# A change to a kernel

A Trainium2 kernel in raw Bass. Each change is traced through the code before it is run; then its result is given, and at the end why.

## The inputs

From the reference program:

~~~python
kernel_name = 'mk_dlrm_tower_d1_rec_r8_2b71e3'
~~~

The reference program's inputs, by name, type and shape:

~~~text
r_dense_features: float32 [2048, 128]
ids: int32 [2048, 26]
tbl_0: float32 [1000, 128]
tbl_1: float32 [1000, 128]
tbl_2: float32 [125000, 128]
tbl_3: float32 [1250, 128]
tbl_4: float32 [1000, 128]
tbl_5: float32 [12500, 128]
tbl_6: float32 [12500, 128]
tbl_7: float32 [12500, 128]
tbl_8: float32 [1000, 128]
tbl_9: float32 [1000, 128]
tbl_10: float32 [1000, 128]
tbl_11: float32 [12500, 128]
tbl_12: float32 [1000, 128]
tbl_13: float32 [1250, 128]
tbl_14: float32 [12500, 128]
tbl_15: float32 [12500, 128]
tbl_16: float32 [1000, 128]
tbl_17: float32 [1250, 128]
tbl_18: float32 [12500, 128]
tbl_19: float32 [1000, 128]
tbl_20: float32 [12500, 128]
tbl_21: float32 [1000, 128]
tbl_22: float32 [12500, 128]
tbl_23: float32 [1250, 128]
tbl_24: float32 [1000, 128]
tbl_25: float32 [1000, 128]
W_top1: float32 [607, 512]
b_top1: float32 [512]
W_top2: float32 [512, 256]
b_top2: float32 [256]
W_top3: float32 [256, 1]
~~~

## The kernel

This version passes the check below.

~~~python
import concourse.bass as bass
from concourse import mybir
from concourse.alu_op_type import AluOpType as ALU
from contextlib import ExitStack
B, F, D = 2048, 26, 128
ROWS = [1000, 1000, 125000, 1250, 1000, 12500, 12500, 12500, 1000, 1000, 1000, 12500, 1000,
        1250, 12500, 12500, 1000, 1250, 12500, 1000, 12500, 1000, 12500, 1250, 1000, 1000]
N1, N2 = 512, 256
P = 128
NF = F + 1
SMALL = min(ROWS)
ONEHOT = [f for f in range(F) if ROWS[f] == SMALL][:8]
GATHERED = [f for f in range(F) if f not in ONEHOT]
NO, NG = len(ONEHOT), len(GATHERED)
CH = 256
TILES = CH // P
NCH = B // CH
Q = 4
NI = NF - 1
QS = CH // Q
UNITS = -(-NG // 2)
UNIT = [GATHERED[2 * u:2 * u + 2] for u in range(UNITS)]
RPP = 8
TP = SMALL // RPP
FS = 32
GPU = 8
GUNITS = QS // GPU
NJ = NF - 1
PAIRS = NF * (NF - 1) // 2
ZC = -(-PAIRS // P)
IDS = [(0, 1), (1, 4), (4, NO)]
ROWS_IN_DOTS = {1: 0, 4: 1, 7: 2}
ROWS_IN_LOOKUPS = {u: u + 3 for u in range(UNITS - 3)}
ROWS_AT_START = [{3: 0, 4: 1, 5: 2, 6: 3, 7: 4}, {1: 5, 3: 6, 6: 7, 7: 8}]
LAYER2_AT, LAYER3_AT = 4, 6
DENSE_AT = 2
MLP_IN_LAST_DOTS = {5: 0, 7: 1}
WEIGHT_DMAS = ZC + 6
DMA = 16
def pair_runs():
    row, runs = 0, []
    for i in range(NF - 1):
        j = i
        while j < NJ:
            block, p0 = divmod(row, P)
            m = min(NJ - j, P - p0)
            runs.append((i, j, m, block, p0))
            row += m
            j += m
    return runs
RUNS = pair_runs()
Z_DMAS = len(RUNS) + 1
def dlrm_tower(nc, dense_t, idx, pair_idx, ids_t, tables, w1, b1, w2, b2, w3, y):
    fp32, fp32r, i32 = mybir.dt.float32, mybir.dt.float32r, mybir.dt.int32
    ACT = mybir.ActivationFunctionType
    dots_dram = nc.dram_tensor("dots_scratch", (2, NI, NJ, CH), fp32, kind="Internal").ap()
    dots_last = nc.dram_tensor("dots_last_scratch", (NI * NJ, CH), fp32, kind="Internal").ap()
    ctx = ExitStack()
    with ctx:
        def sb(name, shape, dt):
            return ctx.enter_context(nc.sbuf_tensor(name, shape, dt))
        def ps(name, shape, dt):
            return ctx.enter_context(nc.psum_tensor(name, shape, dt))
        def sem(name):
            return ctx.enter_context(nc.semaphore(name))
        feat = sb("feat", [P, 2, QS, Q, FS], fp32)
        table_hi = sb("table_hi", [P, NO, RPP * D], fp32r)
        table_lo = sb("table_lo", [P, NO, RPP * D], fp32r)
        onehot = sb("onehot", [P, 2, RPP, CH], fp32r)
        ids_bc = sb("ids_bc", [P, NO, CH], i32)
        rows = sb("rows", [P, UNITS, 2, TILES, D], fp32)
        dense_sb = sb("dense_sb", [P, CH], fp32)
        pair_idx_sb = sb("pair_idx_sb", [P, ZC], i32)
        idx_sb = sb("idx_sb", [P, 2, NG * TILES], i32)
        dots = sb("dots", [P, 2, NJ * QS], fp32)
        zt = sb("zt", [P, ZC + 1, CH], fp32)
        w1_sb = sb("w1_sb", [P, ZC + 1, N1], fp32)
        w2_sb = sb("w2_sb", [P, N1 // P, N2], fp32)
        w3_sb = sb("w3_sb", [P, N2 // P], fp32)
        b1_sb = sb("b1_sb", [P, N1 // P], fp32)
        b2_sb = sb("b2_sb", [P, N2 // P], fp32)
        h1 = sb("h1", [P, N1 // P, CH], fp32)
        h2 = sb("h2", [P, N2 // P, CH], fp32)
        y_sb = sb("y_sb", [P, B // P], fp32)
        row_i = sb("row_i", [P, 1], i32)
        row_f = sb("row_f", [P, 1], fp32)
        ident = sb("ident", [P, P], fp32)
        ids_local = ids_bc[:].bitcast(fp32)
        diag = h1[:, 2, 0:P].bitcast(i32)
        w1_dense2 = h1[:, 0:2, :].rearrange("p a b -> p (a b)")
        feat1 = feat[:, 1].rearrange("p g q f -> p (g q f)")
        def raw_table(u):
            if u == 0:
                return dots[:, 0, 0:RPP * D]
            return feat1[:, (u - 1) * RPP * D:u * RPP * D]
        tr_ps = ps("tr_ps", [P, 2, CH], fp32)
        oh_ps = ps("oh_ps", [P, 512], fp32)
        dot_ps = ps("dot_ps", [P, 2, 2, 512], fp32)
        mlp_ps = ps("mlp_ps", [P, 2, 512], fp32)
        idx_loaded = [sem(f"idx_loaded{p}") for p in range(2)]
        ids_loaded = [sem(f"ids_loaded{j}") for j in range(len(IDS))]
        rows_loaded = [sem(f"rows_loaded{u}") for u in range(UNITS)]
        dense_loaded = sem("dense_loaded")
        table_loaded = [sem(f"table_loaded{u}") for u in range(NO)]
        pair_idx_loaded = sem("pair_idx_loaded")
        pairs_gathered = sem("pairs_gathered")
        last_stored = sem("last_stored")
        dense_out = sem("dense_out")
        weights_loaded = sem("weights_loaded")
        slot_free = sem("slot_free")
        pads_zeroed = sem("pads_zeroed")
        pads0_zeroed = sem("pads0_zeroed")
        iotas_made = sem("iotas_made")
        ids_shifted = sem("ids_shifted")
        row_f_made = sem("row_f_made")
        ident_made = sem("ident_made")
        hi_made = sem("hi_made")
        lo_made = sem("lo_made")
        w1_summed = sem("w1_summed")
        onehot_made = sem("onehot_made")
        transposed = sem("transposed")
        transposed_out = sem("transposed_out")
        looked_up = sem("looked_up")
        looked_up_out = sem("looked_up_out")
        dots_done = sem("dots_done")
        dots_out_act = sem("dots_out_act")
        dots_out_dve = sem("dots_out_dve")
        dots_stored = sem("dots_stored")
        z_loaded = sem("z_loaded")
        l1_done = sem("l1_done")
        h1_made = sem("h1_made")
        l2_done = sem("l2_done")
        h2_made = sem("h2_made")
        l3_done = sem("l3_done")
        y_made = sem("y_made")
        y_stored = sem("y_stored")
        def chunk(h, par):
            return 2 * h + par
        def feat_view(par, f0, nf, step):
            v = feat[:, par].rearrange("p g q f -> p f q g")
            return v[:, f0:f0 + step * (nf - 1) + 1:step]
        def dot_copy(par, v, q):
            p = slice(32 * q, 32 * q + NI)
            dst = dots[p, par, :].rearrange("p (j g) -> p g j", j=NJ)[:, v * GPU:(v + 1) * GPU, :]
            src = dot_ps[p, v % 2, :, 0:GPU // 2 * Q * NJ].rearrange("p k (g q j) -> p k g q j", q=Q, j=NJ)
            return dst.rearrange("p (k g) j -> p k g j", k=2), src[:, :, :, q, :]
        block = ctx.enter_context(nc.Block())
        @block.sync
        def _(sp):
            def load_idx(h, par):
                sp.dma_start(idx_sb[:, par, :], idx[bass.ds(chunk(h, par), 1)].rearrange("a p x -> (a p) x")
                             ).then_inc(idx_loaded[par], DMA)
            def load_ids(h, par, j):
                a, b = IDS[j]
                src = ids_t[bass.ds(chunk(h, par), 1), a:b, :].rearrange("a f b -> a (f b)")
                sp.dma_start(ids_bc[:, a:b, :].rearrange("p f b -> p (f b)"),
                             src.broadcast_to([P, (b - a) * CH])).then_inc(ids_loaded[j], DMA)
            def load_dense(h, par):
                sp.dma_start(dense_sb[:], dense_t[bass.ds(chunk(h, par), 1)].rearrange("a p b -> (a p) b")
                             ).then_inc(dense_loaded, DMA)
            def load_table(u):
                raw = raw_table(u)
                src = tables[ONEHOT[u]].rearrange("(r c) d -> r (c d)", c=RPP)
                sp.dma_start(raw[0:120], src[0:120]).then_inc(table_loaded[u], DMA)
                sp.dma_start(raw[120:TP], src[120:TP]).then_inc(table_loaded[u], DMA)
            def next_dense(h, par):
                sp.wait_ge(dense_out, chunk(h, par) + 1)
                load_dense(*((h, 1) if par == 0 else (h + 1, 0)))
            def next_ids(h, par):
                for j in range(len(IDS)):
                    sp.wait_ge(onehot_made, (chunk(h, par) + 1) * NO + IDS[j][1])
                    load_ids(h + 1, par, j)
            def next_idx(h, par):
                sp.wait_ge(transposed, (chunk(h, par) + 1) * UNITS)
                load_idx(h + 1, par)
            def make_z(h, par, last=False):
                n = chunk(h, par)
                sp.wait_ge(dots_out_act, GUNITS * (n + 1))
                sp.wait_ge(dots_out_dve, GUNITS * (n + 1))
                dst = dots_last.rearrange("(i j) b -> i j b", j=NJ) if last else dots_dram[par]
                stored = last_stored if last else dots_stored
                for q in range(Q):
                    sp.dma_start(dst[:, :, q * QS:(q + 1) * QS],
                                 dots[32 * q:32 * q + NI, par, :].rearrange("p (j g) -> p j g", j=NJ)
                                 ).then_inc(stored, DMA)
                if not (isinstance(n, int) and n == 0):
                    sp.wait_ge(l1_done, N1 // P * n)
                sp.dma_start(zt[:, ZC, :], dense_t[bass.ds(n, 1)].rearrange("a p b -> (a p) b")
                             ).then_inc(z_loaded, DMA)
                if last:
                    return
                sp.wait_ge(dots_stored, Q * DMA * (n + 1))
                for i, j, m, block, p0 in RUNS:
                    sp.dma_start(zt[p0:p0 + m, block, :], dots_dram[par, i, j:j + m, :]).then_inc(z_loaded, DMA)
            load_idx(0, 0)
            load_ids(0, 0, 0)
            load_table(0)
            sp.wait_ge(pads_zeroed, 1)
            load_table(1)
            load_ids(0, 0, 1)
            for u in range(2, 5):
                load_table(u)
            load_ids(0, 0, 2)
            for u in range(5, NO):
                load_table(u)
            load_dense(0, 0)
            load_idx(0, 1)
            for j in range(len(IDS)):
                sp.wait_ge(onehot_made, IDS[j][1])
                load_ids(0, 1, j)
            for c in range(ZC):
                m = min(P, PAIRS - c * P)
                sp.dma_start(w1_sb[0:m, c, :], w1[D + c * P:D + c * P + m, :]).then_inc(weights_loaded, DMA)
            sp.dma_start(w1_sb[:, ZC, :], w1[0:D, :]).then_inc(weights_loaded, DMA)
            sp.wait_ge(ident_made, 1)
            sp.dma_start(w1_dense2, w1[D + PAIRS:, :]).then_inc(weights_loaded, DMA)
            sp.dma_start(w2_sb[:], w2.rearrange("(c p) n -> p c n", p=P)).then_inc(weights_loaded, DMA)
            sp.dma_start(w3_sb[:], w3).then_inc(weights_loaded, DMA)
            sp.dma_start(b1_sb[:], b1).then_inc(weights_loaded, DMA)
            sp.dma_start(b2_sb[:], b2).then_inc(weights_loaded, DMA)
            sp.dma_start(pair_idx_sb[:], pair_idx).then_inc(pair_idx_loaded, DMA)
            next_dense(0, 0)
            next_ids(0, 0)
            next_idx(0, 0)
            make_z(0, 0)
            next_dense(0, 1)
            next_ids(0, 1)
            next_idx(0, 1)
            with sp.Fori(1, NCH // 2 - 1) as h:
                make_z(h - 1, 1)
                next_dense(h, 0)
                next_ids(h, 0)
                next_idx(h, 0)
                make_z(h, 0)
                next_dense(h, 1)
                next_ids(h, 1)
                next_idx(h, 1)
            last = NCH // 2 - 1
            make_z(last - 1, 1)
            next_dense(last, 0)
            make_z(last, 0)
            make_z(last, 1, last=True)
            sp.wait_ge(y_made, NCH)
            sp.dma_start(y, y_sb[:]).then_inc(y_stored, DMA)
            sp.wait_ge(y_stored, DMA)
        @block.gpsimd
        def _(pool):
            nc.gpsimd.iota(row_i[:], [[1, 1]], base=0, channel_multiplier=RPP)
            nc.gpsimd.iota(diag, [[1, P]], base=0, channel_multiplier=-1).then_inc(iotas_made, 1)
            def gathers(h, par):
                pool.wait_ge(idx_loaded[par], DMA * (h + 1))
                pool.sem_inc(slot_free, 1)
                for u in range(UNITS):
                    if not (isinstance(h, int) and h == 0 and par == 0):
                        pool.wait_ge(transposed, (chunk(h, par) - 1) * UNITS + u + 1)
                        pool.sem_inc(slot_free, 1)
                    for k in range(len(UNIT[u])):
                        g = 2 * u + k
                        for t in range(TILES):
                            nc.gpsimd.indirect_dma_start(
                                rows[:, u, k, t, :], None, tables[GATHERED[g]],
                                bass.IndirectOffsetOnAxis(
                                    ap=idx_sb[:, par, g * TILES + t:g * TILES + t + 1], axis=0),
                            ).then_inc(rows_loaded[u], DMA)
            gathers(0, 0)
            gathers(0, 1)
            with pool.Fori(1, NCH // 2) as h:
                gathers(h, 0)
                gathers(h, 1)
            pool.wait_ge(pair_idx_loaded, DMA)
            pool.wait_ge(l1_done, N1 // P * (NCH - 1))
            pool.wait_ge(last_stored, Q * DMA)
            for c in range(ZC):
                m = min(P, PAIRS - c * P)
                nc.gpsimd.indirect_dma_start(
                    zt[0:m, c, :], None, dots_last,
                    bass.IndirectOffsetOnAxis(ap=pair_idx_sb[0:m, c:c + 1], axis=0)).then_inc(pairs_gathered, DMA)
        @block.scalar
        def _(act):
            def split_hi(u):
                act.wait_ge(table_loaded[u], 2 * DMA)
                nc.scalar.activation(table_hi[0:TP, u, :], raw_table(u)[0:TP], ACT.Copy).then_inc(hi_made, 1)
            def dense_to_feat(h, par):
                act.wait_ge(dense_loaded, DMA * (chunk(h, par) + 1))
                nc.scalar.activation(feat_view(par, 0, 1, 1)[:, 0],
                                     dense_sb[:].rearrange("p (q g) -> p q g", q=Q),
                                     ACT.Copy).then_inc(dense_out, 1)
            def transposed_to_feat(h, par, u):
                act.wait_ge(transposed, chunk(h, par) * UNITS + u + 1)
                m, step = len(UNIT[u]), UNIT[u][-1] - UNIT[u][0]
                nc.scalar.activation(feat_view(par, UNIT[u][0] + 1, m, max(step, 1)),
                                     tr_ps[:, 0:m].rearrange("p f (q g) -> p f q g", q=Q),
                                     ACT.Copy).then_inc(transposed_out, 1)
            def looked_up_to_feat(h, par, u):
                act.wait_ge(looked_up, chunk(h, par) * NO + u + 1)
                nc.scalar.activation(feat_view(par, ONEHOT[u] + 1, 1, 1)[:, 0],
                                     oh_ps[:, 0:CH].rearrange("p (q g) -> p q g", q=Q),
                                     ACT.Copy).then_inc(looked_up_out, 1)
            def dots_to_sbuf(h, par, v):
                act.wait_ge(dots_done, chunk(h, par) * GUNITS + v + 1)
                for q in range(Q // 2):
                    last = nc.scalar.activation(*dot_copy(par, v, q), ACT.Copy)
                last.then_inc(dots_out_act, 1)
            def relu1(h, par, x):
                act.wait_ge(l1_done, chunk(h, par) * (N1 // P) + x + 1)
                nc.scalar.activation(h1[:, x, :], mlp_ps[:, x % 2, 0:CH], ACT.Relu,
                                     bias=b1_sb[:, x:x + 1]).then_inc(h1_made, 1)
            def relu2(h, par, x):
                act.wait_ge(l2_done, chunk(h, par) * (N2 // P) + x + 1)
                nc.scalar.activation(h2[:, x, :], mlp_ps[:, x, 0:CH], ACT.Relu,
                                     bias=b2_sb[:, x:x + 1]).then_inc(h2_made, 1)
            def output(h, par):
                n = chunk(h, par)
                act.wait_ge(l3_done, n + 1)
                nc.scalar.activation(y_sb[:, bass.ds(n * TILES, TILES)], mlp_ps[:, 0, 0:TILES],
                                     ACT.Copy).then_inc(y_made, 1)
            def mlp_step(h, par, u):
                if u < N1 // P:
                    relu1(h, par, u)
                if u == LAYER2_AT:
                    for x in range(N2 // P):
                        relu2(h, par, x)
                if u == LAYER3_AT:
                    output(h, par)
            def slot(h, par, dot=None, look=None, mlp=None):
                for v in range(GUNITS):
                    if dot:
                        dots_to_sbuf(*dot, v)
                    if v in ROWS_IN_DOTS:
                        transposed_to_feat(h, par, ROWS_IN_DOTS[v])
                for u in range(NO):
                    if look:
                        looked_up_to_feat(*look, u)
                    if mlp:
                        mlp_step(*mlp, u)
                    if u in ROWS_IN_LOOKUPS:
                        transposed_to_feat(h, par, ROWS_IN_LOOKUPS[u])
                    if u == DENSE_AT:
                        dense_to_feat(h, par)
            for u in range(2):
                split_hi(u)
            for par in range(2):
                for u in range(NO):
                    if par == 0 and u + 2 < NO:
                        split_hi(u + 2)
                    looked_up_to_feat(0, par, u)
                    if u in ROWS_AT_START[par]:
                        transposed_to_feat(0, 0, ROWS_AT_START[par][u])
                if par == 0:
                    dense_to_feat(0, 0)
            slot(0, 1, dot=(0, 0), look=(1, 0))
            act.wait_ge(weights_loaded, WEIGHT_DMAS * DMA)
            act.wait_ge(w1_summed, 1)
            with act.Fori(1, NCH // 2 - 1) as h:
                slot(h, 0, dot=(h - 1, 1), look=(h, 1), mlp=(h - 1, 0))
                slot(h, 1, dot=(h, 0), look=(h + 1, 0), mlp=(h - 1, 1))
            last = NCH // 2 - 1
            slot(last, 0, dot=(last - 1, 1), look=(last, 1), mlp=(last - 1, 0))
            for v in range(GUNITS):
                dots_to_sbuf(last, 0, v)
                if v in ROWS_IN_DOTS:
                    transposed_to_feat(last, 1, ROWS_IN_DOTS[v])
            for u in range(NO):
                mlp_step(last - 1, 1, u)
                if u == DENSE_AT:
                    dense_to_feat(last, 1)
                if u in ROWS_IN_LOOKUPS:
                    transposed_to_feat(last, 1, ROWS_IN_LOOKUPS[u])
            for v in range(GUNITS):
                dots_to_sbuf(last, 1, v)
                if v in MLP_IN_LAST_DOTS:
                    mlp_step(last, 0, MLP_IN_LAST_DOTS[v])
            for u in range(len(MLP_IN_LAST_DOTS), NO):
                mlp_step(last, 0, u)
            for u in range(NO):
                mlp_step(last, 1, u)
        @block.vector
        def _(dve):
            nc.vector.memset(feat[:, 1, :, :, NF:FS], 0.0).then_inc(pads_zeroed, 1)
            nc.vector.memset(feat[:, 0, :, :, NF:FS], 0.0).then_inc(pads0_zeroed, 1)
            dve.wait_ge(iotas_made, 1)
            nc.vector.tensor_copy(row_f[:], row_i[:]).then_inc(row_f_made, 1)
            nc.vector.tensor_scalar(ident[:], diag, 0.0, None, ALU.is_equal).then_inc(ident_made, 1)
            dve.wait_ge(row_f_made, 1)
            def split_lo(u):
                dve.wait_ge(hi_made, u + 1)
                nc.vector.tensor_tensor(table_lo[0:TP, u, :], raw_table(u)[0:TP],
                                        table_hi[0:TP, u, :].bitcast(fp32), ALU.subtract).then_inc(lo_made, 1)
            def shift_ids(h, par, j):
                a, b = IDS[j]
                dve.wait_ge(ids_loaded[j], DMA * (chunk(h, par) + 1))
                nc.vector.tensor_scalar(ids_local[:, a:b, :], ids_bc[:, a:b, :], row_f[:, 0:1], None,
                                        ALU.subtract).then_inc(ids_shifted, 1)
                dve.wait_ge(ids_shifted, chunk(h, par) * len(IDS) + j + 1)
            def make_onehot(h, par, u, c0=0, c1=RPP):
                n = chunk(h, par)
                if c0 == 0 and u in [a for a, b in IDS]:
                    shift_ids(h, par, [a for a, b in IDS].index(u))
                if c0 == 0 and not (isinstance(n, int) and n == 0 and u < 2):
                    dve.wait_ge(looked_up, n * NO + u - 1)
                for c in range(c0, c1):
                    last = nc.vector.tensor_scalar(onehot[0:TP, (NO * par + u) % 2, c, :],
                                                   ids_local[0:TP, u, :], float(c), None, ALU.is_equal)
                if c1 == RPP:
                    last.then_inc(onehot_made, 1)
            def dots_to_sbuf(h, par, v):
                dve.wait_ge(dots_done, chunk(h, par) * GUNITS + v + 1)
                for q in range(Q // 2, Q):
                    last = nc.vector.tensor_copy(*dot_copy(par, v, q))
                last.then_inc(dots_out_dve, 1)
            def slot(dot=None, look=None):
                for v in range(GUNITS):
                    if dot:
                        dots_to_sbuf(*dot, v)
                    if look and v >= GUNITS - 4:
                        u, half = divmod(v - (GUNITS - 4), 2)
                        make_onehot(*look, u, half * RPP // 2, (half + 1) * RPP // 2)
                if look:
                    for u in range(2, NO):
                        make_onehot(*look, u)
            for u in range(NO):
                make_onehot(0, 0, u)
                split_lo(u)
            for u in range(NO):
                make_onehot(0, 1, u)
            dve.wait_ge(weights_loaded, WEIGHT_DMAS * DMA)
            nc.vector.tensor_tensor(w1_sb[:, ZC, :], w1_sb[:, ZC, :], w1_dense2, ALU.add).then_inc(w1_summed, 1)
            slot(dot=(0, 0), look=(1, 0))
            with dve.Fori(1, NCH // 2 - 1) as h:
                slot(dot=(h - 1, 1), look=(h, 1))
                slot(dot=(h, 0), look=(h + 1, 0))
            last = NCH // 2 - 1
            slot(dot=(last - 1, 1), look=(last, 1))
            slot(dot=(last, 0))
            slot(dot=(last, 1))
        @block.tensor
        def _(pe):
            def is_first(h, par, u=0):
                return isinstance(h, int) and h == 0 and par == 0 and u == 0
            def transposes(h, par, u):
                pe.wait_ge(rows_loaded[u], DMA * len(UNIT[u]) * TILES * (chunk(h, par) + 1))
                if not is_first(h, par, u):
                    pe.wait_ge(transposed_out, chunk(h, par) * UNITS + u)
                for k in range(len(UNIT[u])):
                    for t in range(TILES):
                        last = nc.tensor.transpose(tr_ps[:, k, t * P:(t + 1) * P], rows[:, u, k, t, :], ident[:])
                last.then_inc(transposed, 1)
            def lookup(h, par, u):
                n = chunk(h, par)
                if isinstance(n, int) and n == 0:
                    pe.wait_ge(hi_made, u + 1)
                pe.wait_ge(onehot_made, n * NO + u + 1)
                if not is_first(h, par, u):
                    pe.wait_ge(looked_up_out, n * NO + u)
                for part in (table_hi, table_lo):
                    if part is table_lo and isinstance(n, int) and n == 0:
                        pe.wait_ge(lo_made, u + 1)
                    for c in range(RPP):
                        last = nc.tensor.matmul(oh_ps[:, 0:CH], part[0:TP, u, c * D:(c + 1) * D],
                                                onehot[0:TP, (NO * par + u) % 2, c, :],
                                                start=(part is table_hi and c == 0),
                                                stop=(part is table_lo and c == RPP - 1))
                last.then_inc(looked_up, 1)
            def dot_products(h, par, v):
                n = chunk(h, par)
                if v == 0:
                    pe.wait_ge(transposed_out, UNITS * (n + 1))
                    pe.wait_ge(looked_up_out, NO * (n + 1))
                    pe.wait_ge(dense_out, n + 1)
                if not (isinstance(n, int) and n == 0 and v < 2):
                    pe.wait_ge(dots_out_act, n * GUNITS + v - 1)
                    pe.wait_ge(dots_out_dve, n * GUNITS + v - 1)
                for k in range(2):
                    for gi in range(GPU // 2):
                        g = v * GPU + k * (GPU // 2) + gi
                        last = nc.tensor.matmul(dot_ps[0:FS * (Q - 1) + NI, v % 2, k, gi * Q * NJ:(gi + 1) * Q * NJ],
                                                feat[:, par, g].rearrange("p q f -> p (q f)")[:, 0:FS * (Q - 1) + NI],
                                                feat[:, par, g, :, 1:NF],
                                                start=True, stop=True)
                last.then_inc(dots_done, 1)
            def layer1(h, par, x, last_chunk=False):
                n = chunk(h, par)
                first = isinstance(n, int) and n == 0
                if x == 0:
                    pe.wait_ge(z_loaded, DMA * (Z_DMAS * n + (1 if last_chunk else Z_DMAS)))
                    if last_chunk:
                        pe.wait_ge(pairs_gathered, DMA * ZC)
                    if not first:
                        pe.wait_ge(y_made, n)
                if x == 1 and not first:
                    pe.wait_ge(h2_made, n * (N2 // P))
                if x >= 2:
                    pe.wait_ge(h1_made, n * (N1 // P) + x - 1)
                for c in range(ZC + 1):
                    m = PAIRS - c * P if c == ZC - 1 else P
                    last = nc.tensor.matmul(mlp_ps[:, x % 2, 0:CH], w1_sb[0:m, c, x * P:(x + 1) * P],
                                            zt[0:m, c, :], start=(c == 0), stop=(c == ZC))
                last.then_inc(l1_done, 1)
            def layer2(h, par):
                n = chunk(h, par)
                for x in range(N2 // P):
                    for c in range(N1 // P):
                        if x == 0 and c in (0, N1 // P - 1):
                            pe.wait_ge(h1_made, (N1 // P) * (n + 1) - (c == 0))
                        last = nc.tensor.matmul(mlp_ps[:, x, 0:CH], w2_sb[:, c, x * P:(x + 1) * P],
                                                h1[:, c, :], start=(c == 0), stop=(c == N1 // P - 1))
                    last.then_inc(l2_done, 1)
            def layer3(h, par):
                pe.wait_ge(h2_made, (N2 // P) * (chunk(h, par) + 1))
                for t in range(TILES):
                    for c in range(N2 // P):
                        last = nc.tensor.matmul(mlp_ps[:, 0, t:t + 1], h2[:, c, t * P:(t + 1) * P],
                                                w3_sb[:, c:c + 1], start=(c == 0), stop=(c == N2 // P - 1))
                last.then_inc(l3_done, 1)
            def mlp_step(h, par, u, last_chunk=False):
                if u < N1 // P:
                    layer1(h, par, u, last_chunk)
                if u == LAYER2_AT:
                    layer2(h, par)
                if u == LAYER3_AT:
                    layer3(h, par)
            def slot(h, par, dot=None, look=None, mlp=None):
                for v in range(GUNITS):
                    if dot:
                        dot_products(*dot, v)
                    if v in ROWS_IN_DOTS:
                        transposes(h, par, ROWS_IN_DOTS[v])
                for u in range(NO):
                    if look:
                        lookup(*look, u)
                    if mlp:
                        mlp_step(*mlp, u)
                    if u in ROWS_IN_LOOKUPS:
                        transposes(h, par, ROWS_IN_LOOKUPS[u])
            for par in range(2):
                for u in range(NO):
                    lookup(0, par, u)
                    if par == 0 and u == 0:
                        pe.wait_ge(ident_made, 1)
                    if u in ROWS_AT_START[par]:
                        transposes(0, 0, ROWS_AT_START[par][u])
            pe.wait_ge(pads0_zeroed, 1)
            slot(0, 1, dot=(0, 0), look=(1, 0))
            pe.wait_ge(weights_loaded, WEIGHT_DMAS * DMA)
            pe.wait_ge(w1_summed, 1)
            with pe.Fori(1, NCH // 2 - 1) as h:
                slot(h, 0, dot=(h - 1, 1), look=(h, 1), mlp=(h - 1, 0))
                slot(h, 1, dot=(h, 0), look=(h + 1, 0), mlp=(h - 1, 1))
            last = NCH // 2 - 1
            slot(last, 0, dot=(last - 1, 1), look=(last, 1), mlp=(last - 1, 0))
            for v in range(GUNITS):
                dot_products(last, 0, v)
                if v in ROWS_IN_DOTS:
                    transposes(last, 1, ROWS_IN_DOTS[v])
            for u in range(NO):
                mlp_step(last - 1, 1, u)
                if u in ROWS_IN_LOOKUPS:
                    transposes(last, 1, ROWS_IN_LOOKUPS[u])
            for v in range(GUNITS):
                dot_products(last, 1, v)
                if v in MLP_IN_LAST_DOTS:
                    mlp_step(last, 0, MLP_IN_LAST_DOTS[v])
            for u in range(len(MLP_IN_LAST_DOTS), NO):
                mlp_step(last, 0, u)
            for u in range(NO):
                mlp_step(last, 1, u, last_chunk=True)
def kernel(**inputs):
    import numpy as np
    import concourse.bacc as bacc
    from concourse.bass_utils import run_bass_kernel_spmd
    nc = bacc.Bacc("TRN2", target_bir_lowering=False, num_devices=1)
    ids = np.ascontiguousarray(inputs["ids"])
    dense = np.asarray(inputs["r_dense_features"])
    pair_idx = np.zeros((P, ZC), np.int32)
    for i, j, m, block, p0 in RUNS:
        pair_idx[p0:p0 + m, block] = i * NJ + j + np.arange(m)
    arrays = {
        "dense_t": dense.reshape(NCH, CH, D).transpose(0, 2, 1),
        "idx": ids[:, GATHERED].reshape(NCH, TILES, P, NG).transpose(0, 2, 3, 1).reshape(NCH, P, NG * TILES),
        "pair_idx": pair_idx,
        "ids_t": ids[:, ONEHOT].reshape(NCH, CH, NO).transpose(0, 2, 1),
    }
    for f in range(F):
        arrays[f"tbl_{f}"] = inputs[f"tbl_{f}"]
    arrays["W_top1"], arrays["W_top2"] = inputs["W_top1"], inputs["W_top2"]
    for name in ("b_top1", "b_top2", "W_top3"):
        arrays[name] = np.asarray(inputs[name]).reshape(-1, P).T
    arrays = {name: np.ascontiguousarray(a) for name, a in arrays.items()}
    aps = {name: nc.dram_tensor(name + "_dram", a.shape, mybir.dt.from_np(a.dtype), kind="ExternalInput").ap()
           for name, a in arrays.items()}
    y = nc.dram_tensor("y_dram", (P, B // P), mybir.dt.float32, kind="ExternalOutput").ap()
    dlrm_tower(nc, aps["dense_t"], aps["idx"], aps["pair_idx"], aps["ids_t"], [aps[f"tbl_{f}"] for f in range(F)],
               aps["W_top1"], aps["b_top1"], aps["W_top2"], aps["b_top2"], aps["W_top3"], y)
    r = run_bass_kernel_spmd(nc, [{name + "_dram": a for name, a in arrays.items()}], core_ids=[0])
    return r.results[0]["y_dram"].T.reshape(B, 1)
~~~

## The check

Each version is built for the chip and then run in the instruction-level simulator with its race detector on. The run must end, and the outputs must be finite and agree with the reference within bounds. A version can fail by a data race, a semaphore race, a deadlock, NaN or inf, wrong values, a read of memory that it has not written, or a refusal by the build. The simulator fills memory that was never written with NaN and refuses most reads of bytes that still belong to an earlier tile.

## Change 1, to the kernel above

~~~diff
--- before.py
+++ after.py
@@ -9,17 +9,22 @@
 P = 128
 NF = F + 1
 SMALL = min(ROWS)
-ONEHOT = [f for f in range(F) if ROWS[f] == SMALL][:8]
-GATHERED = [f for f in range(F) if f not in ONEHOT]
-NO, NG = len(ONEHOT), len(GATHERED)
+LOOKUPS = (7, 8)
+NO = max(LOOKUPS)
+ONEHOT = [f for f in range(F) if ROWS[f] == SMALL][:NO]
+GATHERED = [[f for f in range(F) if f not in ONEHOT[:k]] for k in LOOKUPS]
 CH = 256
 TILES = CH // P
 NCH = B // CH
 Q = 4
 NI = NF - 1
 QS = CH // Q
-UNITS = -(-NG // 2)
-UNIT = [GATHERED[2 * u:2 * u + 2] for u in range(UNITS)]
+UNITS = -(-max(len(fs) for fs in GATHERED) // 2)
+NR = 2 * UNITS - 1
+def units(fs):
+    pairs = len(fs) - UNITS
+    return [fs[2 * u:2 * u + 2] for u in range(pairs)] + [[f] for f in fs[2 * pairs:]]
+UNIT = [units(fs) for fs in GATHERED]
 RPP = 8
 TP = SMALL // RPP
 FS = 32
@@ -28,15 +33,19 @@
 NJ = NF - 1
 PAIRS = NF * (NF - 1) // 2
 ZC = -(-PAIRS // P)
-IDS = [(0, 1), (1, 4), (4, NO)]
-ROWS_IN_DOTS = {1: 0, 4: 1, 7: 2}
-ROWS_IN_LOOKUPS = {u: u + 3 for u in range(UNITS - 3)}
-ROWS_AT_START = [{3: 0, 4: 1, 5: 2, 6: 3, 7: 4}, {1: 5, 3: 6, 6: 7, 7: 8}]
-LAYER2_AT, LAYER3_AT = 4, 6
+IDS = [[(0, 1), (1, 4), (4, k)] for k in LOOKUPS]
+ROWS_IN_DOTS = {1: 0, 3: 1, 5: 2, 7: 3}
+ROWS_IN_LOOKUPS = {u: u + 4 for u in range(UNITS - 4)}
+ROWS_AT_START = [{3: 0, 4: 1, 5: 2, 6: 3}, {0: 4, 1: 5, 3: 6, 4: 7, 6: 8, 7: 9}]
+LAYER2_AT = 4
 DENSE_AT = 2
-MLP_IN_LAST_DOTS = {5: 0, 7: 1}
+MLP_IN_LAST_DOTS = {5: 0}
 WEIGHT_DMAS = ZC + 6
 DMA = 16
+def before(h, par):
+    return sum(LOOKUPS) * h + sum(LOOKUPS[:par])
+def following(h, par):
+    return (h, 1) if par == 0 else (h + 1, 0)
 def pair_runs():
     row, runs = 0, []
     for i in range(NF - 1):
@@ -68,11 +77,11 @@
         table_lo = sb("table_lo", [P, NO, RPP * D], fp32r)
         onehot = sb("onehot", [P, 2, RPP, CH], fp32r)
         ids_bc = sb("ids_bc", [P, NO, CH], i32)
-        rows = sb("rows", [P, UNITS, 2, TILES, D], fp32)
+        rows = sb("rows", [P, NR, TILES, D], fp32)
         dense_sb = sb("dense_sb", [P, CH], fp32)
         pair_idx_sb = sb("pair_idx_sb", [P, ZC], i32)
-        idx_sb = sb("idx_sb", [P, 2, NG * TILES], i32)
-        dots = sb("dots", [P, 2, NJ * QS], fp32)
+        idx_sb = sb("idx_sb", [P, 2, NR * TILES], i32)
+        dots = sb("dots", [P, NJ * QS], fp32)
         zt = sb("zt", [P, ZC + 1, CH], fp32)
         w1_sb = sb("w1_sb", [P, ZC + 1, N1], fp32)
         w2_sb = sb("w2_sb", [P, N1 // P, N2], fp32)
@@ -91,14 +100,22 @@
         feat1 = feat[:, 1].rearrange("p g q f -> p (g q f)")
         def raw_table(u):
             if u == 0:
-                return dots[:, 0, 0:RPP * D]
+                return dots[:, 0:RPP * D]
+            if u == NO - 1:
+                return zt[:].rearrange("p c b -> p (c b)")
             return feat1[:, (u - 1) * RPP * D:u * RPP * D]
         tr_ps = ps("tr_ps", [P, 2, CH], fp32)
         oh_ps = ps("oh_ps", [P, 512], fp32)
         dot_ps = ps("dot_ps", [P, 2, 2, 512], fp32)
         mlp_ps = ps("mlp_ps", [P, 2, 512], fp32)
+        def lookup_place(par, u):
+            return (par + u) % 2
+        def lookup_back(par, u):
+            return 1 if par == 0 and u == 0 else 2
+        def lookup_psum(par, u):
+            return dot_ps[:, 0, 1, 0:CH] if lookup_place(par, u) else oh_ps[:, 0:CH]
         idx_loaded = [sem(f"idx_loaded{p}") for p in range(2)]
-        ids_loaded = [sem(f"ids_loaded{j}") for j in range(len(IDS))]
+        ids_loaded = [sem(f"ids_loaded{j}") for j in range(len(IDS[0]))]
         rows_loaded = [sem(f"rows_loaded{u}") for u in range(UNITS)]
         dense_loaded = sem("dense_loaded")
         table_loaded = [sem(f"table_loaded{u}") for u in range(NO)]
@@ -139,9 +156,9 @@
         def feat_view(par, f0, nf, step):
             v = feat[:, par].rearrange("p g q f -> p f q g")
             return v[:, f0:f0 + step * (nf - 1) + 1:step]
-        def dot_copy(par, v, q):
+        def dot_copy(v, q):
             p = slice(32 * q, 32 * q + NI)
-            dst = dots[p, par, :].rearrange("p (j g) -> p g j", j=NJ)[:, v * GPU:(v + 1) * GPU, :]
+            dst = dots[p, :].rearrange("p (j g) -> p g j", j=NJ)[:, v * GPU:(v + 1) * GPU, :]
             src = dot_ps[p, v % 2, :, 0:GPU // 2 * Q * NJ].rearrange("p k (g q j) -> p k g q j", q=Q, j=NJ)
             return dst.rearrange("p (k g) j -> p k g j", k=2), src[:, :, :, q, :]
         block = ctx.enter_context(nc.Block())
@@ -151,7 +168,7 @@
                 sp.dma_start(idx_sb[:, par, :], idx[bass.ds(chunk(h, par), 1)].rearrange("a p x -> (a p) x")
                              ).then_inc(idx_loaded[par], DMA)
             def load_ids(h, par, j):
-                a, b = IDS[j]
+                a, b = IDS[par][j]
                 src = ids_t[bass.ds(chunk(h, par), 1), a:b, :].rearrange("a f b -> a (f b)")
                 sp.dma_start(ids_bc[:, a:b, :].rearrange("p f b -> p (f b)"),
                              src.broadcast_to([P, (b - a) * CH])).then_inc(ids_loaded[j], DMA)
@@ -165,10 +182,10 @@
                 sp.dma_start(raw[120:TP], src[120:TP]).then_inc(table_loaded[u], DMA)
             def next_dense(h, par):
                 sp.wait_ge(dense_out, chunk(h, par) + 1)
-                load_dense(*((h, 1) if par == 0 else (h + 1, 0)))
+                load_dense(*following(h, par))
             def next_ids(h, par):
-                for j in range(len(IDS)):
-                    sp.wait_ge(onehot_made, (chunk(h, par) + 1) * NO + IDS[j][1])
+                for j in range(len(IDS[0])):
+                    sp.wait_ge(onehot_made, before(*following(h, par)) + IDS[1 - par][j][1])
                     load_ids(h + 1, par, j)
             def next_idx(h, par):
                 sp.wait_ge(transposed, (chunk(h, par) + 1) * UNITS)
@@ -181,7 +198,7 @@
                 stored = last_stored if last else dots_stored
                 for q in range(Q):
                     sp.dma_start(dst[:, :, q * QS:(q + 1) * QS],
-                                 dots[32 * q:32 * q + NI, par, :].rearrange("p (j g) -> p j g", j=NJ)
+                                 dots[32 * q:32 * q + NI, :].rearrange("p (j g) -> p j g", j=NJ)
                                  ).then_inc(stored, DMA)
                 if not (isinstance(n, int) and n == 0):
                     sp.wait_ge(l1_done, N1 // P * n)
@@ -205,9 +222,12 @@
                 load_table(u)
             load_dense(0, 0)
             load_idx(0, 1)
-            for j in range(len(IDS)):
-                sp.wait_ge(onehot_made, IDS[j][1])
+            for j in range(len(IDS[0])):
+                sp.wait_ge(onehot_made, IDS[0][j][1])
                 load_ids(0, 1, j)
+            next_dense(0, 0)
+            next_ids(0, 0)
+            next_idx(0, 0)
             for c in range(ZC):
                 m = min(P, PAIRS - c * P)
                 sp.dma_start(w1_sb[0:m, c, :], w1[D + c * P:D + c * P + m, :]).then_inc(weights_loaded, DMA)
@@ -219,9 +239,6 @@
             sp.dma_start(b1_sb[:], b1).then_inc(weights_loaded, DMA)
             sp.dma_start(b2_sb[:], b2).then_inc(weights_loaded, DMA)
             sp.dma_start(pair_idx_sb[:], pair_idx).then_inc(pair_idx_loaded, DMA)
-            next_dense(0, 0)
-            next_ids(0, 0)
-            next_idx(0, 0)
             make_z(0, 0)
             next_dense(0, 1)
             next_ids(0, 1)
@@ -254,11 +271,11 @@
                     if not (isinstance(h, int) and h == 0 and par == 0):
                         pool.wait_ge(transposed, (chunk(h, par) - 1) * UNITS + u + 1)
                         pool.sem_inc(slot_free, 1)
-                    for k in range(len(UNIT[u])):
+                    for k in range(len(UNIT[par][u])):
                         g = 2 * u + k
                         for t in range(TILES):
                             nc.gpsimd.indirect_dma_start(
-                                rows[:, u, k, t, :], None, tables[GATHERED[g]],
+                                rows[:, g, t, :], None, tables[UNIT[par][u][k]],
                                 bass.IndirectOffsetOnAxis(
                                     ap=idx_sb[:, par, g * TILES + t:g * TILES + t + 1], axis=0),
                             ).then_inc(rows_loaded[u], DMA)
@@ -287,19 +304,23 @@
                                      ACT.Copy).then_inc(dense_out, 1)
             def transposed_to_feat(h, par, u):
                 act.wait_ge(transposed, chunk(h, par) * UNITS + u + 1)
-                m, step = len(UNIT[u]), UNIT[u][-1] - UNIT[u][0]
-                nc.scalar.activation(feat_view(par, UNIT[u][0] + 1, m, max(step, 1)),
+                fs = UNIT[par][u]
+                m, step = len(fs), fs[-1] - fs[0]
+                nc.scalar.activation(feat_view(par, fs[0] + 1, m, max(step, 1)),
                                      tr_ps[:, 0:m].rearrange("p f (q g) -> p f q g", q=Q),
                                      ACT.Copy).then_inc(transposed_out, 1)
             def looked_up_to_feat(h, par, u):
-                act.wait_ge(looked_up, chunk(h, par) * NO + u + 1)
+                act.wait_ge(looked_up, before(h, par) + u + 1)
                 nc.scalar.activation(feat_view(par, ONEHOT[u] + 1, 1, 1)[:, 0],
-                                     oh_ps[:, 0:CH].rearrange("p (q g) -> p q g", q=Q),
+                                     lookup_psum(par, u).rearrange("p (q g) -> p q g", q=Q),
                                      ACT.Copy).then_inc(looked_up_out, 1)
             def dots_to_sbuf(h, par, v):
-                act.wait_ge(dots_done, chunk(h, par) * GUNITS + v + 1)
+                n = chunk(h, par)
+                act.wait_ge(dots_done, n * GUNITS + v + 1)
+                if v == 0 and not (isinstance(n, int) and n == 0):
+                    act.wait_ge(dots_stored, Q * DMA * n)
                 for q in range(Q // 2):
-                    last = nc.scalar.activation(*dot_copy(par, v, q), ACT.Copy)
+                    last = nc.scalar.activation(*dot_copy(v, q), ACT.Copy)
                 last.then_inc(dots_out_act, 1)
             def relu1(h, par, x):
                 act.wait_ge(l1_done, chunk(h, par) * (N1 // P) + x + 1)
@@ -314,13 +335,13 @@
                 act.wait_ge(l3_done, n + 1)
                 nc.scalar.activation(y_sb[:, bass.ds(n * TILES, TILES)], mlp_ps[:, 0, 0:TILES],
                                      ACT.Copy).then_inc(y_made, 1)
-            def mlp_step(h, par, u):
+            def mlp_step(h, par, u, steps=NO):
                 if u < N1 // P:
                     relu1(h, par, u)
                 if u == LAYER2_AT:
                     for x in range(N2 // P):
                         relu2(h, par, x)
-                if u == LAYER3_AT:
+                if u == steps - 1:
                     output(h, par)
             def slot(h, par, dot=None, look=None, mlp=None):
                 for v in range(GUNITS):
@@ -328,11 +349,11 @@
                         dots_to_sbuf(*dot, v)
                     if v in ROWS_IN_DOTS:
                         transposed_to_feat(h, par, ROWS_IN_DOTS[v])
-                for u in range(NO):
-                    if look:
-                        looked_up_to_feat(*look, u)
+                steps = LOOKUPS[look[1]]
+                for u in range(steps):
+                    looked_up_to_feat(*look, u)
                     if mlp:
-                        mlp_step(*mlp, u)
+                        mlp_step(*mlp, u, steps)
                     if u in ROWS_IN_LOOKUPS:
                         transposed_to_feat(h, par, ROWS_IN_LOOKUPS[u])
                     if u == DENSE_AT:
@@ -340,7 +361,7 @@
             for u in range(2):
                 split_hi(u)
             for par in range(2):
-                for u in range(NO):
+                for u in range(LOOKUPS[par]):
                     if par == 0 and u + 2 < NO:
                         split_hi(u + 2)
                     looked_up_to_feat(0, par, u)
@@ -387,26 +408,29 @@
                 nc.vector.tensor_tensor(table_lo[0:TP, u, :], raw_table(u)[0:TP],
                                         table_hi[0:TP, u, :].bitcast(fp32), ALU.subtract).then_inc(lo_made, 1)
             def shift_ids(h, par, j):
-                a, b = IDS[j]
+                a, b = IDS[par][j]
                 dve.wait_ge(ids_loaded[j], DMA * (chunk(h, par) + 1))
                 nc.vector.tensor_scalar(ids_local[:, a:b, :], ids_bc[:, a:b, :], row_f[:, 0:1], None,
                                         ALU.subtract).then_inc(ids_shifted, 1)
-                dve.wait_ge(ids_shifted, chunk(h, par) * len(IDS) + j + 1)
+                dve.wait_ge(ids_shifted, chunk(h, par) * len(IDS[0]) + j + 1)
             def make_onehot(h, par, u, c0=0, c1=RPP):
-                n = chunk(h, par)
-                if c0 == 0 and u in [a for a, b in IDS]:
-                    shift_ids(h, par, [a for a, b in IDS].index(u))
-                if c0 == 0 and not (isinstance(n, int) and n == 0 and u < 2):
-                    dve.wait_ge(looked_up, n * NO + u - 1)
+                starts = [a for a, b in IDS[par]]
+                if c0 == 0 and u in starts:
+                    shift_ids(h, par, starts.index(u))
+                if c0 == 0 and not (isinstance(h, int) and h == 0 and par == 0 and u < 2):
+                    dve.wait_ge(looked_up, before(h, par) + u + 1 - lookup_back(par, u))
                 for c in range(c0, c1):
-                    last = nc.vector.tensor_scalar(onehot[0:TP, (NO * par + u) % 2, c, :],
+                    last = nc.vector.tensor_scalar(onehot[0:TP, lookup_place(par, u), c, :],
                                                    ids_local[0:TP, u, :], float(c), None, ALU.is_equal)
                 if c1 == RPP:
                     last.then_inc(onehot_made, 1)
             def dots_to_sbuf(h, par, v):
-                dve.wait_ge(dots_done, chunk(h, par) * GUNITS + v + 1)
+                n = chunk(h, par)
+                dve.wait_ge(dots_done, n * GUNITS + v + 1)
+                if v == 0 and not (isinstance(n, int) and n == 0):
+                    dve.wait_ge(dots_stored, Q * DMA * n)
                 for q in range(Q // 2, Q):
-                    last = nc.vector.tensor_copy(*dot_copy(par, v, q))
+                    last = nc.vector.tensor_copy(*dot_copy(v, q))
                 last.then_inc(dots_out_dve, 1)
             def slot(dot=None, look=None):
                 for v in range(GUNITS):
@@ -416,16 +440,18 @@
                         u, half = divmod(v - (GUNITS - 4), 2)
                         make_onehot(*look, u, half * RPP // 2, (half + 1) * RPP // 2)
                 if look:
-                    for u in range(2, NO):
+                    for u in range(2, LOOKUPS[look[1]]):
                         make_onehot(*look, u)
-            for u in range(NO):
+            for u in range(LOOKUPS[0]):
                 make_onehot(0, 0, u)
                 split_lo(u)
-            for u in range(NO):
+            for u in range(LOOKUPS[1]):
+                if LOOKUPS[0] <= u + 3 < NO:
+                    split_lo(u + 3)
                 make_onehot(0, 1, u)
+            slot(dot=(0, 0), look=(1, 0))
             dve.wait_ge(weights_loaded, WEIGHT_DMAS * DMA)
             nc.vector.tensor_tensor(w1_sb[:, ZC, :], w1_sb[:, ZC, :], w1_dense2, ALU.add).then_inc(w1_summed, 1)
-            slot(dot=(0, 0), look=(1, 0))
             with dve.Fori(1, NCH // 2 - 1) as h:
                 slot(dot=(h - 1, 1), look=(h, 1))
                 slot(dot=(h, 0), look=(h + 1, 0))
@@ -438,26 +464,31 @@
             def is_first(h, par, u=0):
                 return isinstance(h, int) and h == 0 and par == 0 and u == 0
             def transposes(h, par, u):
-                pe.wait_ge(rows_loaded[u], DMA * len(UNIT[u]) * TILES * (chunk(h, par) + 1))
+                loads = [DMA * TILES * len(UNIT[p][u]) for p in range(2)]
+                pe.wait_ge(rows_loaded[u], sum(loads) * h + sum(loads[:par + 1]))
                 if not is_first(h, par, u):
                     pe.wait_ge(transposed_out, chunk(h, par) * UNITS + u)
-                for k in range(len(UNIT[u])):
+                for k in range(len(UNIT[par][u])):
                     for t in range(TILES):
-                        last = nc.tensor.transpose(tr_ps[:, k, t * P:(t + 1) * P], rows[:, u, k, t, :], ident[:])
+                        last = nc.tensor.transpose(tr_ps[:, k, t * P:(t + 1) * P], rows[:, 2 * u + k, t, :], ident[:])
                 last.then_inc(transposed, 1)
             def lookup(h, par, u):
-                n = chunk(h, par)
-                if isinstance(n, int) and n == 0:
+                m = before(h, par) + u
+                new_table = isinstance(h, int) and h == 0 and u >= par * LOOKUPS[0]
+                if new_table:
                     pe.wait_ge(hi_made, u + 1)
-                pe.wait_ge(onehot_made, n * NO + u + 1)
-                if not is_first(h, par, u):
-                    pe.wait_ge(looked_up_out, n * NO + u)
+                pe.wait_ge(onehot_made, m + 1)
+                if not (isinstance(m, int) and m < 2):
+                    pe.wait_ge(looked_up_out, m + 1 - lookup_back(par, u))
+                if lookup_place(par, u) and u < 2 and not (isinstance(h, int) and h == 0):
+                    pe.wait_ge(dots_out_act, (chunk(h, par) - 1) * GUNITS - 1)
+                    pe.wait_ge(dots_out_dve, (chunk(h, par) - 1) * GUNITS - 1)
                 for part in (table_hi, table_lo):
-                    if part is table_lo and isinstance(n, int) and n == 0:
+                    if part is table_lo and new_table:
                         pe.wait_ge(lo_made, u + 1)
                     for c in range(RPP):
-                        last = nc.tensor.matmul(oh_ps[:, 0:CH], part[0:TP, u, c * D:(c + 1) * D],
-                                                onehot[0:TP, (NO * par + u) % 2, c, :],
+                        last = nc.tensor.matmul(lookup_psum(par, u), part[0:TP, u, c * D:(c + 1) * D],
+                                                onehot[0:TP, lookup_place(par, u), c, :],
                                                 start=(part is table_hi and c == 0),
                                                 stop=(part is table_lo and c == RPP - 1))
                 last.then_inc(looked_up, 1)
@@ -465,7 +496,8 @@
                 n = chunk(h, par)
                 if v == 0:
                     pe.wait_ge(transposed_out, UNITS * (n + 1))
-                    pe.wait_ge(looked_up_out, NO * (n + 1))
+                    ahead = LOOKUPS[1 - par] - 1 if not (isinstance(n, int) and n == NCH - 1) else 0
+                    pe.wait_ge(looked_up_out, before(h, par) + LOOKUPS[par] + ahead)
                     pe.wait_ge(dense_out, n + 1)
                 if not (isinstance(n, int) and n == 0 and v < 2):
                     pe.wait_ge(dots_out_act, n * GUNITS + v - 1)
@@ -512,12 +544,12 @@
                         last = nc.tensor.matmul(mlp_ps[:, 0, t:t + 1], h2[:, c, t * P:(t + 1) * P],
                                                 w3_sb[:, c:c + 1], start=(c == 0), stop=(c == N2 // P - 1))
                 last.then_inc(l3_done, 1)
-            def mlp_step(h, par, u, last_chunk=False):
+            def mlp_step(h, par, u, steps=NO, last_chunk=False):
                 if u < N1 // P:
                     layer1(h, par, u, last_chunk)
                 if u == LAYER2_AT:
                     layer2(h, par)
-                if u == LAYER3_AT:
+                if u == steps - 1:
                     layer3(h, par)
             def slot(h, par, dot=None, look=None, mlp=None):
                 for v in range(GUNITS):
@@ -525,15 +557,15 @@
                         dot_products(*dot, v)
                     if v in ROWS_IN_DOTS:
                         transposes(h, par, ROWS_IN_DOTS[v])
-                for u in range(NO):
-                    if look:
-                        lookup(*look, u)
+                steps = LOOKUPS[look[1]]
+                for u in range(steps):
+                    lookup(*look, u)
                     if mlp:
-                        mlp_step(*mlp, u)
+                        mlp_step(*mlp, u, steps)
                     if u in ROWS_IN_LOOKUPS:
                         transposes(h, par, ROWS_IN_LOOKUPS[u])
             for par in range(2):
-                for u in range(NO):
+                for u in range(LOOKUPS[par]):
                     lookup(0, par, u)
                     if par == 0 and u == 0:
                         pe.wait_ge(ident_made, 1)
@@ -571,12 +603,17 @@
     nc = bacc.Bacc("TRN2", target_bir_lowering=False, num_devices=1)
     ids = np.ascontiguousarray(inputs["ids"])
     dense = np.asarray(inputs["r_dense_features"])
+    idx = np.zeros((NCH, P, NR, TILES), ids.dtype)
+    for n in range(NCH):
+        for u, fs in enumerate(UNIT[n % 2]):
+            unit_ids = ids[n * CH:(n + 1) * CH, fs].reshape(TILES, P, len(fs))
+            idx[n, :, 2 * u:2 * u + len(fs)] = unit_ids.transpose(1, 2, 0)
     pair_idx = np.zeros((P, ZC), np.int32)
     for i, j, m, block, p0 in RUNS:
         pair_idx[p0:p0 + m, block] = i * NJ + j + np.arange(m)
     arrays = {
         "dense_t": dense.reshape(NCH, CH, D).transpose(0, 2, 1),
-        "idx": ids[:, GATHERED].reshape(NCH, TILES, P, NG).transpose(0, 2, 3, 1).reshape(NCH, P, NG * TILES),
+        "idx": idx.reshape(NCH, P, NR * TILES),
         "pair_idx": pair_idx,
         "ids_t": ids[:, ONEHOT].reshape(NCH, CH, NO).transpose(0, 2, 1),
     }
~~~

### Trace

1. Hunks in order.
- Constants: `LOOKUPS = (7, 8)`, per-parity `GATHERED`, `UNIT` and `IDS`, `UNITS`, `NR`, new step tables, `before`, `following`.
- Buffers: `rows` becomes [P, NR, TILES, D], `idx_sb` resizes, `dots` loses its parity axis.
- `raw_table(7)` becomes `zt`. `lookup_psum` alternates `oh_ps` with `dot_ps[:, 0, 1, 0:CH]`.
- SP: `onehot_made` thresholds; first-chunk refills move ahead of the weights.
- Pool: rows indexed by `g`.
- ACT: `dots_stored` wait, per-parity steps, layer 3 output at `steps - 1`.
- DVE: new onehot wait, `split_lo(7)` later, `w1_summed` after the first slot.
- PE: new waits in `lookup`, `transposes`, `dot_products`.
- Host: `idx` is packed by unit.

2. Shapes. The features with 1000 rows start 0, 1, 4, 8, 9, 10, 12, 16, so `ONEHOT` has 8. `GATHERED` has 19 and 18 entries; UNITS = 10, NR = 19. Parity 0 has 9 pairs and one single; parity 1 has 8 pairs and two singles. With `g = 2 * u + k`, parity 1 unit 8 uses g = 16 and unit 9 uses g = 18; parity 0 unit 9 also uses 18. The largest index is 18, inside `rows`. The host writes `idx[n, :, 2 * u:2 * u + len(fs)]`, the same columns. The hole (g = 17, odd chunks) is zero and never gathered.

3. Space. `rows` goes from 18432 to 19456 bytes, `idx_sb` from 288 to 304, `dots` from 13312 to 6656. Usage falls. PSUM stays 1 + 1 + 4 + 2 = 8 banks.

4. Row waits. `sum(loads) * h + sum(loads[:par + 1])`: unit 8 has loads [64, 32], so (0,0) waits 64, (0,1) 96, (1,0) 160. These are cumulative totals. Pool overwrites unit u only after `transposed` reaches (chunk − 1)·10 + u + 1, so no later gather fills an earlier count. Transposes run 0 to 9 in order at start (0–3, then 4–9) and in slots (0–3 in dots, 4–9 at lookups 0–5, below both 7 and 8).

5. Is the eighth table complete when used? `split_hi(7)` runs at parity 0, u = 5. `split_lo(7)` runs before `make_onehot(0, 1, 4)`, the only u with 7 <= u+3 < 8. `new_table` at (0,1,7) waits `hi_made` 8 and `lo_made` 8. Tables 0–6 are awaited at (0,0,u). Parity 0 never uses table 7.

6. Is a raw table overwritten early? Tables 1–6 lie in `feat1`; ACT first writes there in `looked_up_to_feat(0, 1, 0)`, after `looked_up` 8, which follows PE's wait for `lo_made` 7. Table 0 lies in `dots`, written only after `dots_done`, later in PE order than those waits. Table 7 lies in `zt`, 4·256 = 1024 columns, the width required. SP's first `zt` write follows `dots_out_act` and `dots_out_dve` reaching 8; both splits precede these on their own queues, and the Trainium skill's PSUM page calls the ScalarE and VectorE queues strict FIFO. It warns that same-engine reads after writes need more, but here a semaphore carries the order to SP. Bytes of `feat1` beyond the tables, and its partitions 125–127, were either zeroed or are written as features; pads are finite.

7. Are the two lookup places respected? The places are 0101010 for parity 0 and 10101010 for parity 1. Parity 1 ends on 0 and parity 0 starts on 0, so `lookup_back` is 1 there. Back 2 at (h,0,1) is stricter than its previous user three back. Elsewhere the same place is exactly two back. PE waits `looked_up_out >= m + 1 - back` for the bank; DVE waits `looked_up` with the same number for `onehot`. For (0,1,0), m = 7, the wait is 6, so lookup 5, place 1, has ended. At (1,0,0), m = 15, the wait is 15.

8. Does the shared dot bank collide? The lookup of chunk n follows the dots of chunk n − 2. The last even unit, v = 6, is evacuated at (n−2)·8 + 7 = (n−1)·8 − 1, the number waited for. For (1,0) that is 7; for (3,1), 47. The wait precedes the first place-1 lookup: (par 0, u = 1) or (par 1, u = 0). v = 7 uses the other two banks. ACT and DVE have both left, and no dot matmul runs between a lookup's `start` and `stop`, so the written bits are not cleared midway.

9. Other direction: dots v = 0 of chunk 0 wait `looked_up_out` 0 + 7 + 7 = 14, all but (0,1,7), which is place 0. For parity 1 the unawaited one is parity 0's u = 6, also place 0. For chunk 7 `ahead` is 0 and the total is 45 + 7 + 8 = 60 = 4·15. The bank is empty in each case. A bank-level collision closes here.

10. Single `dots`. ACT and DVE each wait `dots_stored >= 64 * n` at v = 0; stores of chunks 0 to n−1 give exactly that, and chunk n's stores need its own copies first. Chunk 7 waits 448, supplied by chunk 6's `make_z`, which is not `last`.

11. Can this wait cycle? SP reaches chunk n−1's stores after next-dense, next-ids and next-idx for n−1: these need dense n−1, onehots of n and transposes of n−1, all in the slot whose dots are n−2. The preceding `make_z(n-2)` needs `l1_done` for mlp n−3, also in that slot. In the stores' own call, the `l1_done` wait comes after the four stores. At the end, chunk 7's dots need stores of chunk 6, whose SP predecessors need mlp 4, done in `slot(last, 0)`. No cycle.

12. Moved SP refills before weights. `next_dense(0,0)` needs `dense_out` 1, `next_ids(0,0)` needs `onehot_made` 7 + 1, 4, 8, `next_idx` needs `transposed` 10. All occur in prologues that await no weights; transpose 9 comes after lookup (0,1,7). DVE's first slot needs ids of chunk 2, which now load before the weights. PE and ACT await `w1_summed` only after that slot, and DVE makes it after the slot: no loop. ACT's relu writes to `h1` come after `w1_summed`, so `w1_dense2` survives.

13. Ids overwrite. Loading (h+1,0) group 2, rows 4–6, waits for all 8 onehots of (h,1). Loading (h+1,1), rows 4–7, waits for 7 of (h+1,0); row 7 was last read earlier on DVE. Group 2 at start waits for 7. `ids_shifted` stays at 3 per chunk.

14. MLP steps. PE and ACT both pass `steps` = 7 or 8, so layer 3 and output meet at 6 or 7; the tails use NO = 8 on both. `MLP_IN_LAST_DOTS = {5: 0}` and `range(1, NO)` agree. Layer 1 still waits `y_made` n before reusing its bank.

15. Forecast: no fault found. The riskiest new access is the lookup into `dot_ps[:, 0, 1]`; it is closed by `(chunk(h, par) - 1) * GUNITS - 1` one way and by `ahead` the other. The residue is a miscounted dependency in the simulator's race view of `zt`, where step 6 finds an order.

Verdict before the run: it passes the check (chance of passing: 88 in 100).

### Result

The version passed the check.

## Why change 1 passed

A near version failed with a data race:

~~~text
PsumBankConflict: PSUM bank conflict (core 0): PE WRITE(dot_ps) and the earlier Activation READ(dot_ps) both use PSUM bank 3, partitions 0-31, and nothing orders them: the earlier instruction is Activation instruction #108 and engine PE is only synchronized with Activation instructions through #107.
Prior Instruction I-1318 : ACT Activation wait:S[looked_up]>=R[Activation_tmp_1315] out=[dt.float32@feat_set+8205:[[16384, 128], [32, 4], [128, 64]]] in=[dt.float32@dot_ps_set+512:[[2048, 128], [1, 256]], 0, 1, 0] func=ActivationFunctionType.Copy  update:S[looked_up_out]++1
[cut]
~~~

From that version to this one:

~~~diff
--- before.py
+++ after.py
@@ -497,5 +497,6 @@
                 if v == 0:
                     pe.wait_ge(transposed_out, UNITS * (n + 1))
-                    pe.wait_ge(looked_up_out, before(h, par) + LOOKUPS[par])
+                    ahead = LOOKUPS[1 - par] - 1 if not (isinstance(n, int) and n == NCH - 1) else 0
+                    pe.wait_ge(looked_up_out, before(h, par) + LOOKUPS[par] + ahead)
                     pe.wait_ge(dense_out, n + 1)
                 if not (isinstance(n, int) and n == 0 and v < 2):
~~~

The riskiest spot is PSUM bank sharing. Place-1 lookups now write `dot_ps[:, 0, 1, 0:CH]`, the `k == 1` bank of even dot units, and ACT must empty it before the dots issued next, those of the chunk before, reuse it.

`lookup` does not give that order. Lookup (h,1,7) waits `m + 1 - lookup_back(par, u)`, which covers results only through u = 5, so for h >= 1 u = 6, in place 1, is still open when the dots of (h,0) start. The near version's wait, `before(h, par) + LOOKUPS[par]`, covers only the dotted chunk's own lookups. Its message fits. The ACT instruction reads `dot_ps_set+512`, which is `[0, 1]`, and writes `feat_set+8205`. Since 8205 = 8192 + 13, that is parity 1, column 13, or feature 12, which is `ONEHOT[6]`. The PE write is likely an even unit's dot product.

`ahead` adds 7 for parity 0, reaching u = 6, and 6 for parity 1, reaching u = 5. The one result left open, u = 7 or u = 6, lies in place 0, which is `oh_ps`. In the other direction, `(chunk(h, par) - 1) * GUNITS - 1` waits for the evacuation of v = 6.

The deciding rule, that engines sharing a bank and quadrant must be ordered, is in the message and on the Trainium skill's PSUM page, which calls the overlap a hardware error. The chip is not run.

The trace in hindsight. The forecast was right. Step 9 decided it: 14 at chunk 0 leaves only (0,1,7), in place 0, and chunk 7 needs 45 + 7 + 8 = 60. The near version's message shows what happens without that `ahead` term. Step 8 closes the reverse direction, with 7 at (1,0) and 47 at (3,1). The pass settles, for the simulator only, the doubts left over table 7 in `zt`, the single `dots` and the refills moved ahead of the weights. No step's conclusion is found false, but step 6 names the wrong source: the warning on same-engine reads after writes is on the skill's VectorE page, not its PSUM page.

To carry over. When a scratch result moves into a PSUM bank that another product also uses, list the last writer and last reader on each side and count whether each new wait covers the final user of that bank, including work issued one chunk ahead.
